# A change to a kernel

A Trainium2 kernel in raw Bass. Each change is traced through the code before it is run; then its result is given, and at the end why.

## The inputs

From the reference program:

~~~python
kernel_name = 'mk_decoder_preln_d1_seqx_r2_e878f8'
~~~

The reference program's inputs, by name, type and shape:

~~~text
x: float32 [16, 224, 512]
ctx_768: float32 [16, 750, 384]
mask_BxS2_bf1: bool [16, 750]
L0_attn_W_in: float32 [3072, 512]
L0_attn_b_in: float32 [3072]
L0_attn_W_out: float32 [512, 1024]
L0_attn_b_out: float32 [512]
L0_xattn_Wq: float32 [512, 512]
L0_xattn_Wk: float32 [384, 512]
L0_xattn_Wv: float32 [384, 512]
L0_xattn_Wo: float32 [512, 512]
L0_ffn_router_w: float32 [8, 512]
L0_ffn_wg: float32 [8, 512, 2048]
L0_ffn_wu: float32 [8, 512, 2048]
L0_ffn_wd: float32 [8, 2048, 512]
~~~

## The kernel

This version passes the check below. Parts that the changes do not touch are left out, as marked.

~~~python
import concourse.bass as bass
from concourse import mybir
from contextlib import ExitStack
import numpy as np
F32 = mybir.dt.float32
F32R = mybir.dt.float32r
I32 = mybir.dt.int32
U32 = mybir.dt.uint32
ALU = mybir.AluOpType
ACT = mybir.ActivationFunctionType
AX = mybir.AxisListType
B, T, D = 16, 224, 512
# ... lines 13 to 32 left out
class Opening:
    def __init__(self, c, nc):
        W = KD * 3 * SV
        base = nc.sbuf_base
        arena = c.enter_context(nc.sbuf_tensor("arena", [P, 2 * W + 4 * D], F32))
        def place(name, at, shape, dt=F32):
            return nc.alloc_sbuf_tensor_at(name, shape, dt, offset=base + 4 * at)
# ... lines 40 to 47 left out
        at = W + XH * T
        self.ctxt = place("ctxt", at, [KR, KB, C])
        at += KB * C
        self.xt, self.xres = (place(n, at + i * 2 * D, [HT, 2, D]) for i, n in enumerate(("x_xt", "x_xres")))
        at += 4 * D
        self.raws = [place("x_raw0", at, [P, KD, D]), place("x_raw1", at + KQ, [P, CD, D]), raw_v]
        block = 3 * 2 * T
        self.pt = {2 + i: place(f"x_pt{2 + i}", at + i * block, [KR, 3, 2 * T]) for i in range(2)}
        self.yT = place("x_yT", at + 2 * block, [P, KD, T])
        at += KQ + KC
        self.rw, self.xrT1 = place("rw", at, [E, D]), place("x_xrT1", at, [P, KD, HT])
        self.mk8 = place("mk8", at + D, [P, S2], mybir.dt.uint8)
# ... lines 60 to 69 left out
        self.x_loaded, self.c_loaded, self.m_loaded, self.xres_loaded = (
            sem("x_" + n) for n in ("x_loaded", "c_loaded", "m_loaded", "xres_loaded"))
def self_attention(nc, x, ctx, cmask, w_in, b_in, w_out, b_out, w_q, w_k, w_v, router_w, cst, x1, x1n, obias, op):
    with ExitStack() as outer:
# ... lines 74 to 89 left out
        def at(view, b):
            return view[b] if isinstance(b, int) else view[bass.ds(b, 1)].rearrange("o p h d -> (o p) h d")
# ... lines 92 to 123 left out
        with ExitStack() as c:
# ... lines 125 to 145 left out
            with nc.Block() as block:
                @block.sync
                def _(sp):
                    sp.dma_start(ident[:], cst[:, 0:P]).then_inc(ident_loaded, 16)
                    for u in range(32):
                        if u == 2:
                            sp.dma_start(brow[:], b_in.rearrange("(c p) -> c p", p=P)).then_inc(brow_loaded, 16)
                        elif u == 5:
                            sp.dma_start(xt[:], at(xv, 0)).then_inc(x_loaded, 16)
# ... lines 155 to 233 left out
        with ExitStack() as c:
# ... lines 235 to 249 left out
            psT = [c.enter_context(nc.psum_tensor(f"psT{i}", [P, 512], F32)) for i in range(2)]
# ... lines 251 to 270 left out
            with nc.Block() as block:
                @block.sync
                def _(sp):
                    def load_x(b):
                        if not below(b, 1):
                            hold(sp, gate, x_turned, 2 * b)
                        sp.dma_start(xt[:], at(xv, b)).then_inc(x_loaded, 16)
                    def load_res(b):
# ... lines 279 to 281 left out
                        sp.dma_start(xres[:], at(xv, b)).then_inc(xres_loaded, 16)
                    def store_normed(b):
                        hold(sp, gate, normed, SLN_STEPS * b + SLN_STEPS)
                        sp.dma_start(at(nv, b), xn[:]).then_inc(n_stored, 16)
# ... lines 286 to 291 left out
                    def store(b):
                        hold(sp, gate, o_ready, 2 * b + 2)
                        sp.dma_start(at(ov, b), xres[:]).then_inc(stored, 16)
# ... lines 295 to 297 left out
                    def open_cross():
# ... lines 299 to 303 left out
                        sp.dma_start(op.ctxt[:], ctx.rearrange("b (k p) d -> b p k d", p=KR)[0]).then_inc(op.c_loaded, 16)
# ... lines 305 to 330 left out
                def _(pe):
# ... lines 332 to 343 left out
                    def project_v(part, h, o):
                        rows, cols = slice(h * HT, (h + 1) * HT), slice(2 * SV + part * 512, 2 * SV + part * 512 + 512)
                        for k in range(KD):
                            m = mm3(pe, o[0:HT, :], (xT_hi[:, k, rows], xT_lo[:, k, rows]),
                                    (win_hi[:, k, cols], win_lo[:, k, cols]), k == 0, k == KD - 1)
                        m.then_inc(v_full, 1)
# ... lines 350 to 388 left out
                    def extra(b, u, first, last):
# ... lines 390 to 403 left out
                        elif u in (3, 4):
# ... lines 405 to 408 left out
                            project_v(1, u - 3, pv[u - 3])
                        else:
                            if u == 6:
                                pe.wait_ge(v_out, 4 * b + 4)
                            project_v(0, u - 5, pv[u - 5])
                    pe.wait_ge(const_loaded, 48)
                    pe.wait_ge(xT_ready, 2)
                    for u in range(3):
# ... lines 417 to 420 left out
                        if u < 2:
                            project_v(0, u, pv[u])
# ... lines 423 to 459 left out
                def _(act):
# ... lines 461 to 471 left out
                    def out_v(n, part, h):
                        act.wait_ge(v_full, n + 1)
                        act.activation(v[:, h, part * 512:part * 512 + 512], pv[h][0:HT, :], ACT.Copy).then_inc(v_out, 1)
                    def exps(t, par):
                        for hd in range(2):
                            act.wait_ge(s_taken, 2 * t + hd + 1)
                            act.activation(pr[par][:, hd, 0:HT], pr[par][:, hd, 0:HT], ACT.Exp, bias=mx[par][:, hd, 0:1], scale=-1.0,
                                           accum_out=sums[par][:, hd, 0:1])
                            act.activation(pr[par][:, hd, HT:3 * HT], pr[par][:, hd, HT:3 * HT], ACT.Exp, bias=mx[par][:, hd, 1:2],
                                           scale=-1.0, accum_out=sums[par][:, hd, 1:2]).then_inc(p_ready, 1)
# ... lines 482 to 490 left out
                    for u in range(3):
                        out_qk(u, u)
                        if u < 2:
                            out_v(u, 0, u)
                    def batch(b, first, last):
                        t = PAIRS * b
                        for u in range(PAIRS):
# ... lines 498 to 501 left out
                            exps(t + u, u % 2)
# ... lines 503 to 506 left out
                            if u in (3, 4):
                                out_v(4 * b + u - 1, 1, u - 3)
                            elif u in (5, 6) and not last:
                                out_v(4 * b + u - 1, 0, u - 5)
# ... lines 511 to 632 left out
                        residual(B - 1, h)
                    for part in range(4):
                        norm_out(B - 1, part)
def constants():
    c = np.zeros((P, 1024), np.float32)
    c[:, 0:P] = np.eye(P)
    f = np.float32
    p = np.arange(32, dtype=f) / f(31)
    pos = np.arange(T, dtype=f)[None, :] / (f(10000.0) ** p)[:, None].astype(f)
    s, co = np.sin(pos).astype(f), np.cos(pos).astype(f)
    c[:, 128:352] = np.concatenate([s, -s, s, -s])
    c[:, 352:576] = np.concatenate([co] * 4)
    q = np.arange(HT)[:, None]
    k = np.arange(T)[None, :]
    c[0:HT, 576:800] = np.where(k <= q, 0, NEG)
    c[0:HT, 800:1024] = np.where(k <= q + HT, 0, NEG)
    return c
S2, C = 750, 384
KB = 6
KR = S2 // KB
CD = C // P
XH, XD = 16, 32
HALF = S2 // 2
KHALF = (slice(0, 374), slice(374, 750))
SHALF = (slice(0, 376), slice(374, 750))
# ... lines 658 to 665 stand in the diff
U_LAST = [n for n in UNITS if n[0] not in "XC" and n not in ("Q0", "Q1", "K00", "K01", "V00", "V01", "V02", "V03")]
U_LAST = U_LAST + "M1_4 N0_14 N1_14 L_14 N0_15 N1_15 L_15".split()
BANKS = 3
class Bank:
    def __init__(self, at, b, per_batch):
        self.bank = at % BANKS
        self.n = at + b * per_batch
        self.before = at // BANKS + b * (per_batch // BANKS)
        self.after = self.before + 1
def unit_of(b, name):
    if isinstance(b, int) and b == -1:
        return Bank(U_PRE.index(name), 0, 0)
    start = len(U_PRE)
    if isinstance(b, int) and b == 0:
        return Bank(start + U_FIRST.index(name), 0, 0)
    start += len(U_FIRST)
    if isinstance(b, int) and b == 1:
        return Bank(start + U_SECOND.index(name), 0, 0)
    start += len(U_SECOND)
    if isinstance(b, int) and b == B - 1:
        return Bank(start + (B - 3) * len(UNITS) + U_LAST.index(name), 0, 0)
    return Bank(start - 2 * len(UNITS) + UNITS.index(name), b, len(UNITS))
def split_no(b, name):
# ... lines 689 to 701 left out
def cross_attention(nc, x1, x1n, ctx, cmask, w_o, router_w, cst, x2, rows_w, logits, op):
    with ExitStack() as outer:
# ... lines 704 to 709 left out
        with ExitStack() as c:
            xt, xres, ctxt, q_st, mk8 = op.xt, op.xres, op.ctxt, op.q_st, op.mk8
# ... lines 712 to 735 left out
            x_loaded, c_loaded, m_loaded, xres_loaded = op.x_loaded, op.c_loaded, op.m_loaded, op.xres_loaded
# ... lines 737 to 747 left out
            q_placed = [sem(f"q_placed{j}") for j in range(2)]
            xv = x1.rearrange("(b h p) d -> b p h d", p=HT, h=2)
            nv = x1n.rearrange("(b h p) d -> b p h d", p=HT, h=2)
            ov = x2.rearrange("(b h p) d -> b p h d", p=HT, h=2)
            rv = rows_w.rearrange("(b h p) d -> b p h d", p=HT, h=2)[:, :, :, 0:D]
            cv = ctx.rearrange("b (k p) d -> b p k d", p=KR)
            def at(view, b, pat):
                return view[b] if isinstance(b, int) else view[bass.ds(b, 1)].rearrange(pat)
            def below(n, k):
                return isinstance(n, int) and n < k
            def k_mult(g):
                return 16 * (4 if g < 2 else 3)
            def placed(b, g):
                return 224 * b + (64, 128, 176, 224)[g]
            def all_batches(e, body):
                body(0, True, False)
                body(1, False, False)
                with e.Fori(2, B - 1) as b:
                    body(b, False, False)
                body(B - 1, False, True)
            with nc.Block() as block:
                @block.sync
                def _(sp):
                    def load_x(b, turned=None):
# ... lines 772 to 781 stand in the diff
                        if not below(b, 1):
                            hold(sp, gate, stored, 16 * b)
                            hold(sp, gate, xr_ready, 2 * b)
                        sp.dma_start(xres[:], at(xv, b, "o p h d -> (o p) h d")).then_inc(xres_loaded, 16)
                    def store(b, u):
                        hold(sp, gate, pj_free[u.bank], u.after)
                        sp.dma_start(at(ov, b, "o p h d -> (o p) h d"), xres[:]).then_inc(stored, 16)
                    def store_rows(b):
                        hold(sp, gate, xr_ready, 2 * b + 2)
                        sp.dma_start(at(rv, b, "o p h d -> (o p) h d"), xr[:]).then_inc(xr_stored, 16)
                    def place_k(t, b, g, units):
                        for u in units:
                            hold(sp, gate, pj_free[u.bank], u.after)
                        if g == 0:
                            hold(sp, gate, mask_step, 3 * b + 3)
                        if below(t, 1):
                            sp.wait_ge(zeroed, 1)
                        for j in range(4):
                            if not below(t, 2):
                                hold(sp, gate, st_full, 12 * t - 21 + 3 * j)
                            elif isinstance(t, int) and t == 1:
                                sp.wait_ge(s_full, 2 * j + 1)
                            slot, src = k_st[4 * (g % 2) + j], kT[g % 2]
                            rows = slice(32 * j, 32 * j + 32)
                            sp.dma_start(slot[0:32, :].bitcast(F32), src[0][rows, :].bitcast(F32)).then_inc(k_placed[j], 16)
                            sp.dma_start(slot[32:64, :].bitcast(F32), src[1][rows, :].bitcast(F32)).then_inc(k_placed[j], 16)
                            sp.dma_start(slot[64:96, :].bitcast(F32), src[0][rows, :].bitcast(F32)).then_inc(k_placed[j], 16)
                            if g < 2:
                                sp.dma_start(slot[96:97, :].bitcast(F32), mk[96:97, :]).then_inc(k_placed[j], 16)
                    def place_q(b, half, units):
                        for u in units:
                            hold(sp, gate, pj_free[u.bank], u.after)
                        if not below(b, 1):
                            hold(sp, gate, st_full, 48 * b - 24 + 24 * half)
                        for j in range(4):
                            rows = slice(32 * j, 32 * j + 32)
                            for s, p in enumerate((0, 0, 1)):
                                sp.dma_start(q_st[32 * s:32 * s + 32, 8 * half + j:8 * half + 8:4, :].bitcast(F32),
                                             qT[p][rows, 2 * half:2 * half + 2, :].bitcast(F32)).then_inc(q_placed[half], 16)
                    load_x(1, unit_of(-1, "X1"))
                    sp.dma_start(wo[:], w_o.rearrange("(k p) n -> p k n", p=P)).then_inc(wo_loaded, 16)
                    sp.wait_ge(op.stored, 16 * B)
                    sp.wait_ge(op.n_stored, 16 * B)
                    place_q(0, 0, [unit_of(-1, "Q0"), unit_of(-1, "Q1")])
                    place_k(0, 0, 0, [unit_of(-1, "K00"), unit_of(-1, "K01")])
# ... lines 827 to 833 stand in the diff
                            load_res(b - 1)
                            store_rows(b - 2)
                        place_k(t + 2, b, 2, [unit_of(b, "K20"), unit_of(b, "K21")])
                        if more:
                            load_x(b + 2, unit_of(b, "X1"))
                        place_k(t + 3, b, 3, [unit_of(b, "K30"), unit_of(b, "K31")])
                        if not first:
                            store(b - 1, unit_of(b, "O1"))
                        if not last:
                            place_q(b + 1, 0, [unit_of(b, "Q0"), unit_of(b, "Q1")])
                        if not last:
                            place_k(t + 4, b + 1, 0, [unit_of(b, "K00"), unit_of(b, "K01")])
                    body(0, True, False, True)
                    body(1, False, False, True)
                    with sp.Fori(2, B - 2) as b:
                        body(b, False, False, True)
                    body(B - 2, False, False, False)
                    body(B - 1, False, True, False)
                    load_res(B - 1)
                    store_rows(B - 2)
                    sp.wait_ge(last_added, 2)
                    sp.dma_start(ov[B - 1], xres[:]).then_inc(stored, 16)
                    sp.wait_ge(xr_ready, 2 * B - 1)
                    sp.wait_ge(last_norm, 1)
# ... lines 858 to 923 left out
                def _(pe):
# ... lines 925 to 928 left out
                    def done(u):
                        pe.wait_ge(pj_free[u.bank], u.after)
# ... lines 931 to 936 left out
                    def turn_ctx(u, b, k, s):
                        pe.wait_ge(c_loaded, 16 * b + 16)
                        o = bank(u)
                        for i in range(3):
                            m = pe.transpose(o[:, i * KR:(i + 1) * KR], ctxt[:, 3 * s + i, k * P:(k + 1) * P], ident[0:KR, 0:KR])
# ... lines 942 to 953 left out
                        o, cols, rows = bank(u), slice(g * P, (g + 1) * P), KHALF[s]
                        for k in range(CD):
                            m = mm3(pe, o[:, 0:rows.stop - rows.start], (wk[0][:, k, cols], wk[1][:, k, cols]),
                                    (cT[0][:, k, rows], cT[1][:, k, rows]), k == 0, k == CD - 1)
                        m.then_inc(pj_full, 1)
                    def project_v(u, half, r):
                        o, rows, cols = bank(u), slice(r * KR, (r + 1) * KR), slice(half * 256, half * 256 + 256)
                        for k in range(CD):
                            m = mm3(pe, o[0:KR, 0:256], (cT[0][:, k, rows], cT[1][:, k, rows]), (wv[0][:, k, cols], wv[1][:, k, cols]),
                                    k == 0, k == CD - 1)
                        m.then_inc(pj_full, 1)
                    def project_out(u, b, h):
                        pe.wait_ge(y_ready, 4 * b + 4)
                        o = bank(u)
                        for k in range(KD):
                            m = pe.matmul(o[0:HT, :], yT[:, k, h * HT:(h + 1) * HT], wo[:, k, :], start=(k == 0), stop=(k == KD - 1))
                        m.then_inc(pj_full, 1)
                    def turn_rows(u, b, h, wait=True):
                        if wait:
                            pe.wait_ge(xr_ready, 2 * b + h + 1)
                        o = bank(u)
                        for k in range(KD):
                            m = pe.transpose(o[:, k * HT:(k + 1) * HT], xr[:, h, k * P:(k + 1) * P], ident[0:HT, 0:HT])
                        m.then_inc(pj_full, 1)
                    def route(u, *n_units):
                        for x in n_units:
                            done(x)
                        o = bank(u)
                        for h in range(2):
                            for k in range(KD):
                                m = pe.matmul(o[0:HT, h * E:(h + 1) * E], xrT[h][:, k, :], rwT[:, k, :], start=(k == 0), stop=(k == KD - 1))
                        m.then_inc(pj_full, 1)
                    def turn_max(u, t, i):
                        pe.wait_ge(m_twice, 2 * t + i + 1)
                        o = bank(u)
                        pe.transpose(o[0:M_END, 0:HT], mx[:, i, :], ident[0:HT, 0:HT]).then_inc(pj_full, 1)
                    def scores(t, g, j, h):
                        n, head = 8 * t + 2 * j + h, 4 * g + j
                        if not below(n, 1):
                            pe.wait_ge(s_taken, n)
                        for s in range(2):
                            m = pe.matmul(psS[0:HT, s, 0:376], q_st[0:97, head, h * HT:(h + 1) * HT],
                                          k_st[4 * (g % 2) + j][0:97, SHALF[s]], start=True, stop=True)
                        m.then_inc(s_full, 1)
                    def shifted(t, g, j, units):
                        for i in units:
                            n = 12 * t + 3 * j + i
                            if not below(n, 2):
                                pe.wait_ge(exp_done, n - 1)
                            for s in range(2):
                                r = 2 * i + s
                                m = pe.matmul(psE[(j + i) % 2][0:KR, s * T:(s + 1) * T],
                                              k_st[4 * (g % 2) + j][0:M_END, r * KR:(r + 1) * KR],
# ... lines 1007 to 1036 left out
                    project_q(unit_of(-1, "Q0"), 0, unit_of(-1, "X0"), unit_of(-1, "X1"))
                    project_q(unit_of(-1, "Q1"), 1)
                    project_k(unit_of(-1, "K00"), 0, 0, unit_of(-1, "C00"), unit_of(-1, "C10"))
                    project_k(unit_of(-1, "K01"), 0, 1, unit_of(-1, "C11"))
                    for r in range(4):
                        project_v(unit_of(-1, f"V0{r}"), 0, r)
                    pe.wait_ge(rw_out, 1)
                    pe.wait_ge(zeroed, 1)
                    pe.wait_ge(wo_loaded, 16)
                    def body(b, first, last):
                        t = 4 * b
                        old = not below(b, 2)
                        def U(name):
                            return unit_of(b, name)
                        def first_gap(g, j):
                            n, nxt, ng = t + g, not (last and g == 3), (g + 1) % 4
                            if j < 2 and nxt:
                                project_k(U(f"K{ng}{j}"), ng, j, *([U("C21" if j else "C20")] if g == 3 else []))
                            elif j == 2:
                                if g == 0:
                                    project_v(U("V05"), 0, 5)
                                elif g == 1:
                                    project_v(U("V12"), 1, 2)
                                elif g == 2 and not last:
                                    turn_ctx(U("C00"), b + 1, 0, 0)
                                    turn_ctx(U("C10"), b + 1, 1, 0)
                                elif g == 3 and not last:
                                    project_v(U("V02"), 0, 2)
                            elif j == 3:
                                turn_max(U(f"M0_{g}"), n, 0)
                                if g == 0 and not last:
                                    turn_x(U("X0"), b + 1, 0)
                                elif g == 1 and old:
# ... lines 1070 to 1075 stand in the diff
                                if g == 0:
                                    project_v(U("V04"), 0, 4)
                                elif g == 1:
# ... lines 1079 to 1085 stand in the diff
                                    project_out(U("O1"), b - 1, 1)
                            elif j == 1:
                                if pprev:
                                    totals(n - 2, g)
                                if g == 0:
                                    project_q(U("Q2"), 2)
                                elif g == 1:
# ... lines 1093 to 1099 stand in the diff
                                if g == 0:
                                    project_q(U("Q3"), 3)
                                elif g == 1:
                                    project_v(U("V13"), 1, 3)
                                    if old:
                                        turn_rows(U("N0"), b - 2, 0)
                                elif g == 2 and not last:
                                    project_q(U("Q0"), 0, U("X0"))
                                    turn_ctx(U("C20"), b + 1, 2, 0)
                                elif g == 3 and not last:
                                    project_v(U("V03"), 0, 3)
                            else:
                                if g == 0 and not last:
                                    turn_x(U("X1"), b + 1, 1)
                                elif g == 1:
                                    if not first:
                                        project_out(U("O0"), b - 1, 0)
                                    if old:
                                        route(U("L"), U("N0"), U("N1"))
                                elif g == 2 and not last:
                                    project_q(U("Q1"), 1)
                                    turn_ctx(U("C11"), b + 1, 1, 1)
                        for g in range(4):
                            n, prev, gp = t + g, not (first and g == 0), (g + 3) % 4
                            if g % 2 == 0:
                                pe.wait_ge(q_placed[g // 2], 192 * b + 192)
                            for j in range(4):
                                pe.wait_ge(k_placed[j], placed(b, g))
                                scores(n, g, j, 0)
                                if prev:
                                    if j == 0:
                                        done(U(f"M0_{gp}") if g else unit_of(b - 1, "M0_3"))
                                    elif j == 2:
                                        done(U(f"M1_{g}"))
                                    shifted(n - 1, gp, j, (0, 1))
                                first_gap(g, j)
                                if prev:
                                    shifted(n - 1, gp, j, (2,))
                                scores(n, g, j, 1)
                                second_gap(g, j)
                            if prev:
                                if g == 1:
                                    done(U("V05"))
                                elif g == 3:
                                    done(U("V15"))
                                values(n - 1, gp)
# ... lines 1146 to 1151 left out
                    done(last("M0_3"))
# ... lines 1153 to 1171 left out
                    route(*(last(f"{x}_14") for x in ("L", "N0", "N1")))
# ... lines 1173 to 1175 left out
                    route(*(last(f"{x}_15") for x in ("L", "N0", "N1")))
                @block.scalar
                def _(act):
# ... lines 1179 to 1184 left out
                                       ACT.Copy).then_inc(hi_done, 1)
                    def high_ctx(u, k, s):
                        o = full(u)
                        act.activation(cT[0][:, k, s * HALF:(s + 1) * HALF], o[:, 0:HALF], ACT.Copy).then_inc(hi_done, 1)
                    def high_q(u, b, i):
                        if i == 0:
                            act.wait_ge(valid_done, b + 1)
                        if i in (0, 2) and not below(b, 1):
                            act.wait_ge(q_placed[i // 2], 192 * b)
                        o = full(u)
                        act.activation(qT[0][:, i, :], o[:, 0:T], ACT.Copy, scale=valid[:, 0:1]).then_inc(hi_done, 1)
                    def high_k(u, b, g, s):
                        if s == 0 and not below(4 * b + g, 2):
                            for j in range(4):
                                act.wait_ge(k_placed[j], placed(b, g - 2) if g > 1 else placed(b - 1, g + 2))
                        o, cols = full(u), KHALF[s]
                        act.activation(kT[g % 2][0][:, cols], o[:, 0:cols.stop - cols.start], ACT.Copy).then_inc(hi_done, 1)
                    def out_v(u, half, r):
                        o = full(u)
                        act.activation(v[:, r, half * 256:half * 256 + 256], o[0:KR, 0:256], ACT.Copy).then_inc(pj_free[u.bank], 1)
                    def high_max(u, g, i):
                        o, head = full(u), 4 * g + 2 * i
                        for h in range(2):
# ... lines 1208 to 1213 stand in the diff
                                for j in range(4):
                                    act.wait_ge(k_placed[j], placed(b - 1, 1))
                            act.wait_ge(m_loaded, 16 * b + 16)
                            act.activation(mk[:], mk8[:], ACT.Copy).then_inc(mask_step, 1)
                        elif i == 1:
                            act.wait_ge(valid_done, b + 1)
                            act.wait_ge(mask_step, 3 * b + 1)
                            act.activation(mk[96:97, :], mk[96:97, :], ACT.Copy, scale=BIG, bias=-BIG).then_inc(mask_step, 1)
                        else:
                            act.wait_ge(mask_step, 3 * b + 2)
                            act.activation(mk[96:97, :], mk[96:97, :], ACT.Copy, scale=valid[96:97, :]).then_inc(mask_step, 1)
                    def normalise(b, halves=range(2)):
                        if isinstance(b, int) and b == B - 1:
                            act.wait_ge(rln, RLN_STEPS * B + 20)
                        else:
                            act.wait_ge(newton, NEWTON_STEPS * b + NEWTON_STEPS)
                        if not below(b, 1):
                            act.wait_ge(xr_stored, 16 * b)
                        for h in halves:
                            act.activation(xr[:, h, :], xres[:, h, :], ACT.Identity, bias=lnw[:, 6 + h:7 + h],
                                           scale=lnw[:, 2 + h:3 + h]).then_inc(xr_ready, 1)
                    def out_rows(u, h):
                        o = full(u)
                        act.activation(xrT[h][:], o[:, 0:4 * HT].rearrange("p (k t) -> p k t", k=KD), ACT.Copy).then_inc(pj_free[u.bank], 1)
                    def out_logits(u, b):
                        o = full(u)
                        dst = logits[:, 2 * b:2 * b + 2, :] if isinstance(b, int) else logits[:, bass.ds(2 * b, 2), :]
                        act.activation(dst, o[0:HT, 0:2 * E].rearrange("p (h e) -> p h e", h=2), ACT.Copy).then_inc(pj_free[u.bank], 1)
                    def exps(t, j, units):
                        n = 4 * t + j
                        if 0 in units and not below(t, 1):
                            act.wait_ge(pt_summed, n - 3)
                        for i in units:
                            act.wait_ge(st_full, 3 * n + i + 1)
                            act.activation(pt[j][:, i, :], psE[(j + i) % 2][0:KR, 0:2 * T], ACT.Exp,
                                           scale=XD ** -0.5).then_inc(exp_done, 1)
# ... lines 1250 to 1262 left out
                    for r in range(4):
                        out_v(unit_of(-1, f"V0{r}"), 0, r)
                    act.wait_ge(op.stored, 16 * B)
                    act.wait_ge(op.n_stored, 16 * B)
                    def body(b, first, last):
                        t = 4 * b
                        old = not below(b, 2)
                        def U(name):
                            return unit_of(b, name)
                        def first_gap(g, j):
# ... lines 1273 to 1275 left out
                            elif j == 2:
                                if g == 0:
                                    out_v(U("V05"), 0, 5)
                                elif g == 1:
                                    out_v(U("V12"), 1, 2)
                                elif g == 2 and not last:
                                    high_ctx(U("C00"), 0, 0)
                                    high_ctx(U("C10"), 1, 0)
                                elif g == 3 and not last:
                                    out_v(U("V02"), 0, 2)
                            elif j == 3:
                                high_max(U(f"M0_{g}"), g, 0)
                                if g == 0 and not last:
                                    high_x(U("X0"), 0)
                                elif g == 1 and old:
                                    out_rows(U("N1"), 1)
                                elif g == 2 and not last:
                                    high_ctx(U("C01"), 0, 1)
                        def second_gap(g, j):
                            gp, prev = (g + 3) % 4, not (first and g == 0)
                            if j == 0:
                                if g == 0:
                                    out_v(U("V04"), 0, 4)
                                elif g == 1:
# ... lines 1300 to 1306 stand in the diff
                                if g == 0:
                                    high_q(U("Q2"), b, 2)
                                elif g == 1:
                                    out_v(U("V11"), 1, 1)
                                    if not last:
# ... lines 1312 to 1318 stand in the diff
                                if g == 0:
                                    high_q(U("Q3"), b, 3)
                                elif g == 1:
                                    out_v(U("V13"), 1, 3)
                                    if old:
                                        out_rows(U("N0"), 0)
                                elif g == 2 and not last:
                                    high_q(U("Q0"), b + 1, 0)
                                    high_ctx(U("C20"), 2, 0)
                                elif g == 3 and not last:
                                    out_v(U("V03"), 0, 3)
                            else:
                                if g == 0:
                                    if not last:
                                        high_x(U("X1"), 1)
                                    if old:
                                        normalise(b - 2)
                                elif g == 1:
                                    if not last:
                                        mask(b + 1, 1)
                                        mask(b + 1, 2)
                                    if old:
                                        out_logits(U("L"), b - 2)
                                elif g == 2 and not last:
                                    high_q(U("Q1"), b + 1, 1)
                                    high_ctx(U("C11"), 1, 1)
                        for g in range(4):
# ... lines 1346 to 1355 stand in the diff
                    exps(n - 1, 0, range(3))
                    high_max(unit_of(B - 1, "M1_4"), 3, 1)
                    for j in range(1, 4):
                        exps(n - 1, j, range(3))
                    for h in range(2):
                        out_rows(unit_of(B - 1, f"N{h}_14"), h)
                    out_logits(unit_of(B - 1, "L_14"), B - 2)
                    normalise(B - 1, [0])
                    out_rows(unit_of(B - 1, "N0_15"), 0)
                    out_logits(unit_of(B - 1, "L_15"), B - 1)
                @block.vector
                def _(dve):
                    def any_key(b):
                        dve.wait_ge(mask_step, 3 * b + 1)
                        dve.tensor_reduce(valid[:], mk[:], AX.X, ALU.max).then_inc(valid_done, 1)
                    def hi_ready(b, name):
                        dve.wait_ge(hi_done, split_no(b, name) + 1)
                    def low_x(b, h):
                        u, name = unit_of(b, f"X{h}"), f"X{h}"
                        hi_ready(b, name)
                        cols = slice(h * HT, (h + 1) * HT)
                        dve.tensor_tensor(xT[1][:, :, cols], pj[u.bank][:, 0:4 * HT].rearrange("p (k t) -> p k t", k=KD),
                                          xT[0][:, :, cols].bitcast(F32), ALU.subtract).then_inc(pj_free[u.bank], 1)
                    def low_ctx(b, k, s):
# ... lines 1380 to 1455 left out
                    def body(b, first, last):
                        t = 4 * b
                        old = not below(b, 2)
                        def U(name):
                            return unit_of(b, name)
                        def first_gap(g, j):
                            n, prev, pprev, gp = t + g, not (first and g == 0), not (first and g < 2), (g + 3) % 4
                            if j == 0:
                                if g == 1 and not last:
                                    low_x(b, 1)
                                elif g == 2 and not first:
                                    residual(U("O0"), b - 1, 0)
                            elif j == 1:
                                if prev:
# ... lines 1470 to 1473 left out
                            else:
                                if g == 0:
                                    low_q(b, 3)
                                if pprev:
                                    out_y(n - 2, (g + 2) % 4, U("O1") if g == 2 and not first else None)
                                if g == 2 and not last:
                                    low_ctx(b, 2, 0)
                        def second_gap(g, j):
# ... lines 1482 to 1490 left out
                            elif j == 1:
                                if g == 2 and not first:
                                    residual(U("O1"), b - 1, 1)
# ... lines 1494 to 1571 left out
CAP = int(1.25 * N / E)
SLOT_TILES = -(-CAP // P)
REST = CAP - (SLOT_TILES - 1) * P
# ... lines 1575 to 1605 left out
def experts(nc, out, w_g, w_u, w_d, cst, rows_w, logits):
    with ExitStack() as c:
# ... lines 1608 to 1651 left out
        S = {n: sem("e_" + n) for n in names}
        first_rows = [sem(f"first_rows{t}") for t in range(SLOT_TILES)]
        names = ("c_loaded", "step", "shifted", "exped", "sorted", "w_ready", "w_stored", "w_turned", "counted", "summed", "totals",
                 "carried", "placed", "pos_turned", "one_ready", "one_used", "tabled", "same_ready")
        c_loaded, step, shifted, exped, sorted_, w_ready, w_stored, w_turned, counted, summed, totals, carried, placed, pos_turned, \
            one_ready, one_used, tabled, same_ready = (sem("g_" + n) for n in names)
        CH = CAP // 2
        halves = (slice(0, CH), slice(CH, CAP))
        split = (slice(0, CH), slice(CH, CAP - REST))
# ... lines 1661 to 1665 left out
        def table_place(e):
            bank, at = (psQ, 0) if e == 0 else (psT, 2 * SLOT_TILES * (e % 6))
            return bank[:, at:at + 2 * SLOT_TILES]
# ... lines 1669 to 1673 left out
        with nc.Block() as block:
            @block.sync
            def _(sp):
# ... lines 1677 to 1707 left out
                sp.dma_start(consts[:], cst[:, 1024:C_END]).then_inc(c_loaded, 16)
                sp.dma_start(ident[:], cst[:, 0:P]).then_inc(c_loaded, 16)
# ... lines 1710 to 1778 left out
            def _(pe):
                pe.wait_ge(c_loaded, 32)
# ... lines 1781 to 1896 left out
            def _(act):
# ... lines 1898 to 1900 left out
                def step(n, e, f, next_=True, turned=None):
# ... lines 1902 to 1905 left out
                    def split_h(s):
                        act.wait_ge(S["mul"], 2 * n + s + 1)
                        act.activation(h_hi[i][:, split[s]], h[f % RING][:, split[s]], ACT.Copy).then_inc(S["h_hi"], 1)
# ... lines 1909 to 1943 left out
                act.wait_ge(c_loaded, 32)
# ... lines 1945 to 1955 left out
            def _(dve):
# ... lines 1957 to 1960 left out
                def done(ins):
                    nonlocal k
                    k += 1
                    ins.then_inc(step, 1)
                    dve.wait_ge(step, k)
# ... lines 1966 to 1975 left out
                dve.wait_ge(c_loaded, 32)
# ... lines 1977 to 2026 left out
                at = psP[0:HT, 0:2 * P].rearrange("p (h c) -> p h c", h=2)
                def places(cols):
                    done(dve.tensor_scalar(hi[:, :, cols], at[:, :, cols], float(P) + 0.5, None, ALU.is_ge))
                    for t in range(2, SLOT_TILES):
                        done(dve.scalar_tensor_tensor(hi[:, :, cols], at[:, :, cols], float(P * t) + 0.5, hi[:, :, cols],
                                                      ALU.is_ge, ALU.add))
                    done(dve.scalar_tensor_tensor(lo[:, :, cols], hi[:, :, cols], -float(P), at[:, :, cols], ALU.mult, ALU.add))
# ... lines 2034 to 2084 left out
                def step_of(n, i, ring, next_=True, f=None, turned=None):
# ... lines 2086 to 2089 left out
                    def split_h(s):
                        dve.wait_ge(S["h_hi"], 2 * n + s + 1)
                        dve.tensor_tensor(h_lo[i][:, split[s]], h[ring][:, split[s]], h_hi[i][:, split[s]].bitcast(F32),
# ... lines 2093 to 2171 left out
~~~

## The check

Each version is built for the chip and then run in the instruction-level simulator with its race detector on. The run must end, and the outputs must be finite and agree with the reference within bounds. A version can fail by a data race, a semaphore race, a deadlock, NaN or inf, wrong values, a read of memory that it has not written, or a refusal by the build. The simulator fills memory that was never written with NaN and refuses most reads of bytes that still belong to an earlier tile. The race detector takes semaphore waits and drains, with what follows from them, as order. Queue order serves between TensorE's matmuls and transposes, except in the row-tile case below; on another engine it does not order a compute instruction's write after an earlier compute instruction's read, whatever the distance. It also counts as data races, when nothing orders them, two engines on one PSUM bank and 32-partition quadrant, reads included; two matmuls from different row tiles of one tiling mode into one bank and quadrant; and two Pool instructions in which different Q7 cores both read or both write the same 16 partitions, the cores being counted from each operand's start partition. A wait on an engine's compute instruction covers its earlier compute instructions. Most reads of SBUF or PSUM bytes last written under another tensor's name are refused, padding included.

## Change 1, to the kernel above

~~~diff
--- before.py
+++ after.py
@@ -658,8 +658,8 @@
 BIG = float(2.0 ** 100)
 UNITS = ("K10 V04 M1_0 K11 Q2 V05 Q3 M0_0 X0 X1 "
          "K20 V10 M1_1 K21 V11 V12 V13 N0 M0_1 N1 O0 L "
-         "K30 M1_2 O1 K31 V14 V15 C00 C10 Q0 C20 M0_2 C01 Q1 C11 "
-         "K00 C21 V00 M1_3 K01 V01 V02 V03 M0_3").split()
+         "K30 M1_2 O1 K31 V14 C00 C10 Q0 C20 M0_2 C01 Q1 C11 "
+         "K00 C21 V15 M1_3 K01 V01 V02 V03 M0_3 V00").split()
 U_PRE = "X0 X1 C00 C10 C20 C01 C11 C21 Q0 Q1 K00 K01 V00 V01 V02 V03".split()
 U_FIRST = [n for n in UNITS if n not in ("M1_0", "O0", "O1", "N0", "N1", "L")]
 U_SECOND = [n for n in UNITS if n not in ("N0", "N1", "L")]
@@ -772,10 +772,9 @@
                         if turned is not None:
                             hold(sp, gate, pj_full, turned.n + 1)
                         sp.dma_start(xt[:], at(nv, b, "o p h d -> (o p) h d")).then_inc(x_loaded, 16)
-                    def load_ctx(b):
+                    def load_mask(b):
                         if not below(b, 1):
                             hold(sp, gate, mask_step, 3 * b)
-                        sp.dma_start(ctxt[:], at(cv, b, "o p k d -> (o p) k d")).then_inc(c_loaded, 16)
                         sp.dma_start(mk8[:], cmask[b:b + 1, :].to_broadcast((P, S2)) if isinstance(b, int)
                                      else cmask[bass.ds(b, 1), :].to_broadcast((P, S2))).then_inc(m_loaded, 16)
                     def load_res(b):
@@ -827,7 +826,7 @@
                     def body(b, first, last, more):
                         t = 4 * b
                         if not last:
-                            load_ctx(b + 1)
+                            load_mask(b + 1)
                         place_k(t + 1, b, 1, [unit_of(b, "K10"), unit_of(b, "K11")])
                         place_q(b, 1, [unit_of(b, "Q2"), unit_of(b, "Q3")])
                         if not below(b, 2):
@@ -1070,6 +1069,8 @@
                                     turn_rows(U("N1"), b - 2, 1)
                                 elif g == 2 and not last:
                                     turn_ctx(U("C01"), b + 1, 0, 1)
+                                elif g == 3 and not last:
+                                    project_v(U("V00"), 0, 0)
                         def second_gap(g, j):
                             n, prev, pprev = t + g, not (first and g == 0), not (first and g < 2)
                             if j == 0:
@@ -1079,7 +1080,8 @@
                                     project_v(U("V10"), 1, 0)
                                 elif g == 3 and not last:
                                     turn_ctx(U("C21"), b + 1, 2, 1)
-                                    project_v(U("V00"), 0, 0)
+                                if g == 3:
+                                    project_v(U("V15"), 1, 5)
                                 if prev:
                                     turn_max(U(f"M1_{g}"), n - 1, 1)
                                 if g == 2 and not first:
@@ -1093,7 +1095,6 @@
                                     project_v(U("V11"), 1, 1)
                                 elif g == 2:
                                     project_v(U("V14"), 1, 4)
-                                    project_v(U("V15"), 1, 5)
                                 elif not last:
                                     project_v(U("V01"), 0, 1)
                             elif j == 2:
@@ -1208,6 +1209,8 @@
                             act.activation(q_st[96:M_END, head:head + 2, h * HT:(h + 1) * HT],
                                            o[96:M_END, 0:HT].unsqueeze(1).to_broadcast((MROWS, 2, HT)), ACT.Identity,
                                            bias=ident[96:M_END, 96:97], scale=sel[96:M_END, h:h + 1]).then_inc(m_high, 1)
+                    def load_ctx(b):
+                        act.dma_start(ctxt[:], at(cv, b, "o p k d -> (o p) k d")).then_inc(c_loaded, 16)
                     def mask(b, i):
                         if i == 0:
                             if not below(b, 1):
@@ -1300,7 +1303,8 @@
                                     out_v(U("V10"), 1, 0)
                                 elif g == 3 and not last:
                                     high_ctx(U("C21"), 2, 1)
-                                    out_v(U("V00"), 0, 0)
+                                if g == 3:
+                                    out_v(U("V15"), 1, 5)
                                 if prev:
                                     high_max(U(f"M1_{g}"), gp, 1)
                             elif j == 1:
@@ -1312,7 +1316,6 @@
                                         mask(b + 1, 0)
                                 elif g == 2:
                                     out_v(U("V14"), 1, 4)
-                                    out_v(U("V15"), 1, 5)
                                 elif not last:
                                     out_v(U("V01"), 0, 1)
                             elif j == 2:
@@ -1346,10 +1349,14 @@
                             n, prev = t + g, not (first and g == 0)
                             for j in range(4):
                                 if prev:
-                                    exps(n - 1, j, range(3) if j == 3 else (0, 1))
+                                    exps(n - 1, j, range(3) if j == 3 and g < 3 else (0, 1))
+                                if j == 0 and g == 0 and not last:
+                                    load_ctx(b + 1)
                                 first_gap(g, j)
-                                if prev and j < 3:
+                                if prev and (j < 3 or g == 3):
                                     exps(n - 1, j, (2,))
+                                if j == 3 and g == 3 and not last:
+                                    out_v(U("V00"), 0, 0)
                                 second_gap(g, j)
                     all_batches(act, body)
                     n = 4 * B
~~~

### Trace

1. Hunks in order.
- `UNITS`: V15 moves from after V14 to after C21, and V00 moves from after C21 to the end. This alters bank (`at % 3`) and count numbers.
- sync: `load_ctx` becomes `load_mask`, and the `ctxt` DMA leaves the sync queue.
- sync `body` calls `load_mask(b + 1)`.
- tensor `first_gap(3, 3)` gains V00.
- tensor `second_gap(3, 0)` loses V00 and gains V15, also in the last batch.
- tensor `second_gap(2, 1)` loses V15.
- scalar gains `load_ctx`, a DMA into `ctxt` raising `c_loaded`.
- scalar `second_gap(3, 0)` and `(2, 1)` mirror the tensor moves.
- scalar loop: `load_ctx(b + 1)` at g=0, j=0; `exps` split differently at g=3, j=3; `out_v` of V00 after it.

2. Unit count. The lines now hold 10, 12, 13 and 10 names, 45 in all against 10+12+14+9 = 45 before. 45 divides by 3, so `per_batch // BANKS` = 15 stays exact. U_FIRST drops six names (39), and U_SECOND drops three (42). The numbering holds.

3. Does the tensor issue order match the list? New indices: K30 22, M1_2 23, O1 24, K31 25, V14 26, C00 27, C10 28, Q0 29, C20 30, M0_2 31, C01 32, Q1 33, C11 34, K00 35, C21 36, V15 37, M1_3 38, K01 39, V01 40, V02 41, V03 42, M0_3 43, V00 44. Code for g=2: j=1 issues V14; j=2 issues C00 and C10, then Q0 and C20; j=3 issues M0_2 and C01, then Q1 and C11. Code for g=3: K00; C21, V15, M1_3; K01; V01; V02; V03; M0_3, V00. Same order. In the last batch V15, M1_3, M0_3 follow K31 and V14, as U_LAST filters them. Order agrees.

4. Can the scalar order stall the tensor queue? At g=3, j=3 the tensor engine issues `shifted` (0,1), M0_3, V00, `shifted` (2,). V00 (44) reuses the bank of V02 (41), freed at j=2. The scalar engine does `exps` (0,1), M0_3, `exps` (2,), then `out_v` V00. The exp of unit 2 needs `shifted` (2,), which follows V00's matmuls; those do not need V00's evacuation. K10 of the next batch reuses the bank of V03 (42). No cycle appears in these lines. The interior of `bank` is left out, but `self.before` and BANKS fit a wait for the unit three earlier.

5. The `ctxt` load. The earlier readers are the `turn_ctx` transposes of the preceding context, the last of them C21. On the scalar queue `high_ctx(U("C21"), 2, 1)` calls `full(u)`, apparently the `pj_full` wait, and it comes before the next batch's `load_ctx`. A wait on a tensor instruction covers its earlier ones, so C20, C11 and the rest are covered too. For b=0 the preamble scalar lines are left out in part; it presumably evacuates C21 of unit -1 before `out_v` of V00. `c_loaded` has one DMA in flight at a time: `turn_ctx` waits `16 * b + 16`, and the next DMA is issued after those transposes. The Trainium skill's DMA page allows a plain copy from the ACT queue. `ctxt` and `cv` are both existing names, and `cv` is defined in the enclosing scope. This closes.

6. The mask load keeps `hold(sp, gate, mask_step, 3 * b)` before overwriting `mk8`; `mask(b, 0)` waits `m_loaded` at `16 * b + 16`. Unchanged.

7. `v` writes. V00 of b+1 writes `v[:, 0, 0:256]` while half 0 is read by `values` for groups 0 and 1, issued at the ends of g=1 and g=2. V00's matmul comes later on the tensor queue, and `out_v` waits for it. V15 writes `v[:, 5, 256:512]`, and `values(n-1, 2)` at the end of g=3 waits `done(U("V15"))`. The previous batch's group 3 was consumed at g=0. The destination side is ordered.

8. The source side of V15. What does it read, and who has overwritten it? `project_v(u, 1, 5)` has `rows = slice(5 * KR, 6 * KR)` = 625..749, and reads `cT[0][:, k, rows]` and `cT[1][:, k, rows]` for k = 0, 1, 2. There is one `cT` pair (high and low), not one per batch. `high_ctx(u, k, s)` writes `cT[0][:, k, s*375:(s+1)*375]`. With s=1 that is 375..749, which contains 625..749.

9. Batch 0 by hand. At g=2, j=3 the C01 and C11 units of `b + 1` = 1 are turned and written to k=0 and k=1, columns 375..749. At g=3, j=0 C21 of batch 1 is turned, and the next tensor work is V15 of batch 0. Before, V15 stood ahead of C00, so all batch 0 readers were done before any rewrite. Now V15 sees batch 1's context in k=0 and k=1. V15 (37) reuses the bank of C11 (34), so the C11 release has been awaited; those two slabs are settled and belong to the wrong batch. The values for rows 625..749, half 1, are wrong in every batch but the last.

10. Is the k=2 slab even ordered? The scalar write `cT[0][:, 2, 375:750]` for C21 follows only C21's `pj_full`. V15's matmuls come after C21 on the tensor queue, with no `done(U("C21"))` between `turn_ctx(U("C21"), b + 1, 2, 1)` and `project_v(U("V15"), 1, 5)`. The bank wait reaches only C11, and K00 before it waited `C20`. In the other direction, C21's write waits for count C21+1, which V15 (one later) has not to meet. So the ACT write of `cT[0][:, 2, 625:750]` and the tensor read of those bytes have no order. The vector engine's low half in `low_ctx` writes `cT[1]` after ACT's `hi_done` and is unordered likewise. V00, which used to stand here, read columns 0..124, outside C21's 375..749; that disjointness is gone.

11. Could a hidden wait close it? `project_v` is printed in full apart from `bank(u)` and `mm3`. A wait inside `bank` for this bank's previous user is C11, not C21, since C21 sits in another bank (36 % 3 = 0 against 37 % 3 = 1). In batch 0 the U_FIRST indices shift both together, so adjacent units still differ. The suspicion stands.

12. Weighing. Two faults share one cause: V15 of batch b now runs after the next batch's context has entered `cT`. The stale-batch values would be found only in the output comparison. The unordered C21 write against V15's read arises in batch 0, g=3, on every schedule, with the race detector on during the run. The race is therefore met first. No deadlock, space or build fault was seen. The forecast is a data race on `cT`, with wrong values behind it.

Verdict before the run: it fails with a data race (chance of passing: 3 in 100).

### Result

The version failed with a data race.

~~~text
RaceCondition: Single-core race (core 0)
WRITE(cT0) without proper synchronization with prior op READ(cT0) which is PE instruction #8184, but this WRITE is only synchronized with PE instructions through #8176.
Prior Instruction I-6604 :  PE Matmult out=[dt.float32@x_pj2_set:[[512, 125], [1, 256]]] in=[dt.float32r@wv1_56_set+1280:[[1536, 128], [1, 256]], dt.float32r@cT0_set+2125:[[2250, 128], [1, 125]]] start_tensor_calc=False stop_tensor_calc=False tile_size=(128, 128) tile_position=(0, 0) 
Current Instruction I-9465 : ACT Activation wait:S[x_pj_full]>=47 out=[dt.float32r@cT0_set+1875:[[2250, 128], [1, 375]]] in=[dt.float32@x_pj1_set:[[512, 128], [1, 375]], 0, 1, 0] func=ActivationFunctionType.Copy  update:S[x_hi_done]++1
~~~

## Trying a fix

Step 10 found this. The read at `cT0_set+2125` is V15's k=2 slab, column 625 (2 * 750 + 625); the write at `+1875` is C21 of batch 1, waiting only for 47 (16 + 30 + 1), before V15 signals. V15 must precede C01, the first overwrite of its columns.

~~~diff
--- before.py
+++ after.py
@@ -659,6 +659,6 @@
 UNITS = ("K10 V04 M1_0 K11 Q2 V05 Q3 M0_0 X0 X1 "
          "K20 V10 M1_1 K21 V11 V12 V13 N0 M0_1 N1 O0 L "
-         "K30 M1_2 O1 K31 V14 C00 C10 Q0 C20 M0_2 C01 Q1 C11 "
-         "K00 C21 V15 M1_3 K01 V01 V02 V03 M0_3 V00").split()
+         "K30 M1_2 O1 K31 V14 V15 C00 C10 Q0 C20 M0_2 C01 Q1 C11 "
+         "K00 C21 M1_3 K01 V01 V02 V03 M0_3 V00").split()
 U_PRE = "X0 X1 C00 C10 C20 C01 C11 C21 Q0 Q1 K00 K01 V00 V01 V02 V03".split()
 U_FIRST = [n for n in UNITS if n not in ("M1_0", "O0", "O1", "N0", "N1", "L")]
@@ -1081,6 +1081,4 @@
                                 elif g == 3 and not last:
                                     turn_ctx(U("C21"), b + 1, 2, 1)
-                                if g == 3:
-                                    project_v(U("V15"), 1, 5)
                                 if prev:
                                     turn_max(U(f"M1_{g}"), n - 1, 1)
@@ -1096,4 +1094,5 @@
                                 elif g == 2:
                                     project_v(U("V14"), 1, 4)
+                                    project_v(U("V15"), 1, 5)
                                 elif not last:
                                     project_v(U("V01"), 0, 1)
@@ -1304,6 +1303,4 @@
                                 elif g == 3 and not last:
                                     high_ctx(U("C21"), 2, 1)
-                                if g == 3:
-                                    out_v(U("V15"), 1, 5)
                                 if prev:
                                     high_max(U(f"M1_{g}"), gp, 1)
@@ -1317,4 +1314,5 @@
                                 elif g == 2:
                                     out_v(U("V14"), 1, 4)
+                                    out_v(U("V15"), 1, 5)
                                 elif not last:
                                     out_v(U("V01"), 0, 1)
~~~

V15 now reads `cT` before C01, C11 and C21 are turned, so each overwrite waits for a `pj_full` count beyond V15's, and the values belong to the right batch. The list stays at 45 names and both queues follow it. V00 keeps its late place and `ctxt` its load on the scalar queue. The remaining risk is an ordering in left-out lines around those two moves, such as the preamble before the first `load_ctx`, that the first race hid. Chance of passing: 88 in 100.

The patched version passed the check.

The pass confirms the cause: with V15 back ahead of C01, no `cT` race is reported. It cures the fault, but the version was not run on a chip. Change 1 loses V15's later place and keeps V00's, the `ctxt` load on the scalar queue and the `exps` split, none tested alone. That each overwrite waits past V15's count rests on the left-out `full`. No other printed place needs mending.

## Why change 1 failed

By the check, only semaphore waits and drains, with what follows from them, order one engine against another. Before the change V15 stood ahead of C00, so the evacuations of C01, C11 and C21 waited for counts that included it.

A chip would be harmed: the Trainium skill's architecture page says engines run in parallel and need semaphores between them. If `bank` waits for its previous user, k=0 and k=1 also hold the next batch's data (inferred, not run).

The trace in hindsight. The forecast was right. Steps 8 to 10 decided it: they found the source bytes and the missing order, and the message confirms that pair and direction, in batch 0.

Step 11 is false in its numbers: "36 % 3 = 0 against 37 % 3 = 1". `unit_of` adds a start, so in batch 0 the units are 46 and 47, banks 1 and 2; in a middle batch 43 and 44 (leaving out whole batches of 45), again banks 1 and 2. The conclusion that the banks differ holds.

Step 5's preamble ("presumably evacuates") and the reading of `bank` in steps 4 and 9 to 11 rested on left-out lines; steps 9 and 10 state it as fact.

The second fault, the next batch's context in k=0 and k=1, was shown by no run, since the race ended the first one. It is absent from the patched version, where V15 precedes C00.

To carry over. When a reader is moved later in a software-pipelined schedule, list every write of the next batch into its single-buffered source and check that each write is still ordered after the moved reader, for example by a wait count that includes it.
